# A change to a kernel

A Trainium2 kernel in raw Bass for eight cores. Each change is traced through the code before it is run; then its result is given, and at the end why.

## The inputs

From the reference program:

~~~python
kernel_name = 'mk_sandwich_d1_jaxref_r8_8caa69'
~~~

The reference program's inputs, by name, type and shape, before any split over the cores:

~~~text
L0_attn_x: float32 [16, 256, 128]
L0_attn_fw_in_w: float32 [512, 128]
L0_attn_fw_conv_w: float32 [256, 1, 4]
L0_attn_fw_conv_b: float32 [256]
L0_attn_fw_xproj_w: float32 [40, 256]
L0_attn_fw_dt_w: float32 [256, 8]
L0_attn_fw_dt_b: float32 [256]
L0_attn_fw_Alog: float32 [256, 16]
L0_attn_fw_Dp: float32 [256]
L0_attn_fw_out_w: float32 [128, 256]
L0_attn_bw_in_w: float32 [512, 128]
L0_attn_bw_conv_w: float32 [256, 1, 4]
L0_attn_bw_conv_b: float32 [256]
L0_attn_bw_xproj_w: float32 [40, 256]
L0_attn_bw_dt_w: float32 [256, 8]
L0_attn_bw_dt_b: float32 [256]
L0_attn_bw_Alog: float32 [256, 16]
L0_attn_bw_Dp: float32 [256]
L0_attn_bw_out_w: float32 [128, 256]
L0_attn_proj_w: float32 [128, 256]
L0_attn_proj_b: float32 [128]
L0_attn_ln_w: float32 [128]
L0_attn_ln_b: float32 [128]
L0_ffn_w1_w: float32 [512, 128]
L0_ffn_w1_s: float32 [512]
L0_ffn_w2_w: float32 [512, 128]
L0_ffn_w2_s: float32 [512]
L0_ffn_h1_w: float32 [512, 512]
L0_ffn_h1_s: float32 [512]
L0_ffn_h2_w: float32 [512, 512]
L0_ffn_h2_s: float32 [512]
L0_ffn_w3_w: float32 [128, 512]
L0_ffn_w3_s: float32 [128]
~~~

## The kernel

This version passes the check below. Parts that the changes do not touch are left out, as marked.

~~~python
import concourse.bass as bass
from concourse import mybir
from contextlib import ExitStack
CORES = 8
ALL_SEQS, L, C = 16, 256, 128
SEQS = ALL_SEQS // CORES
DI, NS, RANK, TAPS = 256, 16, 8, 4
HID = 512
NT = L // 128
DT = DI // 128
NQ = 2 * DT
NJ, DW = 4, 32
NK = NS // NJ
NR = 128 // DW
HL = L // 2
HT = HID // 128
EPS = 1e-5
SMALL = 2.0 ** -7
LEAST_A = 1e-18
FAR = 1e21
NDA = 3
NDB = 2
NEAR = 4
NG = 4
GT = L // NG
NREP = 2
NW = 3
TABLES = {"exp": 6, "silu": 18, "gelu": 10}
WARM = 4
WARM_UP = 10
NTAIL = 5
GROUPS = (((0,), (1,), (2, 3)), ((0, 1), (2, 3)))
def steps(text):
    return text.split()
ACT_RSTD = ("f0", "b0")
TILES = [(0, q, 0, L) for q in range(NQ)] + [(SEQS - 1, q, 0, HL) for q in range(DT)] \
    + [(SEQS - 1, q, 0, L) for q in range(DT, NQ)] + [(SEQS - 1, q, HL, HL) for q in range(DT)]
ALL_UNITS = NR * len(TILES)
ON_DVE = (ALL_UNITS - 2, ALL_UNITS - 1)
BACKS = ((0, (0, 1)), (1, (0,)), (1, (1,)))
ORDER = {
# ... lines 42 to 84 left out
    "pool": steps("f1:rstd p12 prod0 prod1 f0:du2 f0:mark2 prod2 prod3 prod4 prod5 prod6 prod7 prod8 prod9 prod10 "
# ... lines 86 to 88 left out
                   "b1:rstd_d b2:rstd_d"),
    "sp": steps("c00 cl00 ffn0 ffn1 ffn2 dstore01 rep1 ffn3 ffn4 dstore02 c01 rep2 cl01 affine rep3 c10 ffn5 ffn6 ffn7 "
                 "dstore10 rep4 c11 rep5 cl10 dstore12 cl11 ffn8 ffn9 rep6 rep7 rep8 rep9 out0 out1 out2"),
}
PE_ORDER = ORDER["pe"]
WARM = 5
STREAMS = ("f0", "f1", "b0", "b1", "b2")
def stream(step):
    if step[2:3] == ":":
        return step[:2]
    return "setup" if step in ("a_exp", "a_neg", "p12", "d_diag", "we", "fold", "w3", "taps", "tap_cols") else "scan"
def value(engine, step):
    mine = [s for s in ORDER[engine] if stream(s) == stream(step)]
    return mine.index(step) + 1
SHARED = [steps(r) for r in (
    "f0:in2 f0:in3", "f0:z0 f0:z1", "f0:z2 f0:z3", "f0:dt2 f0:dt3", "f1:in0 f1:in1", "f1:in2 f1:in3",
    "f1:z0 f1:z1", "f1:z2 f1:z3", "f1:dt0 f1:dt1", "f1:dt2 f1:dt3")] \
    + [[f"b0:{n}{m}", f"b0:{n}{m + 1}"] for n in ("a", "b", "h1_", "h2_") for m in range(0, HT, 2)] \
    + [[f"b1:{n}{m}" for m in range(HT)] for n in ("a", "b", "h1_", "h2_")]
def rounds_of(order):
    found = []
    for step in order:
        if not any(step in r for r in found):
            together = next((r for r in SHARED if step in r), [step])
            found.append(sorted(together, key=PE_ORDER.index))
    return found
BANK_ROUNDS = rounds_of([s.replace("early", "combine") for s in PE_ORDER
                         if s == "b2:early" or stream(s) not in ("setup", "scan", "b2")])
TAIL_ROUNDS = rounds_of([s for s in PE_ORDER if stream(s) == "b2" and s not in ("b2:early", "b2:combine")])
def bank_round(step):
    for rounds, banks in ((BANK_ROUNDS, NW), (TAIL_ROUNDS, NTAIL)):
        for i, r in enumerate(rounds):
            if step in r:
                return rounds, banks, i, r.index(step)
def filled(step):
    rounds, _, i, _ = bank_round(step)
    return rounds[i][-1]
def readers(step):
    s, name = step.split(":")
    n = name[-1]
    kind = name[:-1]
    if name[:4] == "warm":
        return []
    if name == "xT":
        return [("act", step)]
    if name == "combine":
        return [("act", f"{s}:x1")]
    if name == "w3":
        return [("dve", f"{s}:norm_d")]
    if kind == "dt":
        group = [g for g in GROUPS[int(s[1])] if int(n) in g][0]
        return [("dve", f"{s}:delta{group[0]}")]
    return {"in": [("dve", f"{s}:conv{n}")], "z": [("act", f"{s}:silu_z{n}")], "xd": [("act", f"{s}:xd{n}")],
            "bt": [("dve", f"{s}:diag{n}")],
            "dut": [("act", step)], "a": [("act", f"{s}:silu{n}")],
            "b": [("dve", f"{s}:mul{n}")], "h1_": [("act", f"{s}:gelu1_{n}")], "h2_": [("act", f"{s}:gelu2_{n}")]}[kind]
def unit(u):
    s, q, l, n = TILES[u // NR]
    return s, q, q // DT, u % NR, l, n
def on_pool(u):
    return u not in ON_DVE
def products_before(u, pool):
    return sum(on_pool(v) == pool for v in range(u))
def goes_on(u):
    return unit(u)[5] < L and unit(u)[4] == 0
def first_of(s, d):
    return min(u for u in range(ALL_UNITS) if unit(u)[0] == s and unit(u)[2] == d)
def build(nc, x, w, out):
    f32 = mybir.dt.float32
    ALU, ACT, AX = mybir.AluOpType, mybir.ActivationFunctionType, mybir.AxisListType
    c_dram = nc.dram_tensor("c_rows", (SEQS, 2, NS, L), f32).ap()
    delta_dram = nc.dram_tensor("delta_rows", (SEQS, NQ, DW, NR, L), f32).ap()
    x_seq = x.rearrange("s (h p) c -> s p h c", p=128)
    out_seq = out.rearrange("s (h p) c -> s p h c", p=128)
    with ExitStack() as ctx:
        def sb(name, shape, dtype=f32):
            return ctx.enter_context(nc.sbuf_tensor(name, shape, dtype))
        def sem(name):
            return ctx.enter_context(nc.semaphore(name))
        REP = sb("delta_rep", [128, NREP, NR, L])
        CR = sb("c_rep", [128, SEQS, 2, NK, L])
        DA = sb("decays", [128, NDA, NK * L])
        DG = sb("b_on_diagonals", [128, 2, NG, NS // 2, GT])
        DUT = sb("du_t", [128, NQ, NG, 128])
        PR = sb("prod", [128, 2, NR, NK, L])
        AR = sb("a_rep", [128, 2 * DT * NR, NK])
        HS = sb("state_between_stretches", [128, DT * NR, NK])
        XNT = sb("xn_t", [128, SEQS, L])
        U = sb("u", [128, SEQS, NQ, L])
        SZ = sb("silu_z", [128, SEQS, NQ, L])
        XD = sb("x_dbl", [128, SEQS, 2, L])
        RELU, EX, LN = (sb(n, [128, NQ, L]) for n in ("dt_relu", "exp_abs", "ln_exp"))
        big = sb("exp_is_large", [128, NQ, L], mybir.dt.uint8)
        DEL, DU = sb("delta", [128, SEQS, NQ, L]), sb("du", [128, NQ, L])
        X2T = sb("x2_t", [128, SEQS, L])
        first_ffn = sb("ffn_of_sequence_0", [128, 2, HT, L])
        second_ffn = sb("ffn_of_sequence_1", [128, 2, HT, L])
        XT, X1 = sb("x_tok", [128, SEQS, NT, C]), sb("x1", [128, SEQS, NT, C])
        TA = sb("normed", [128, SEQS, NT, C])
        ST, MV = sb("stats", [128, SEQS, 5, NT, 6]), sb("mean_var", [128, SEQS, 5, NT, 2])
        VE, RS = (sb(n, [128, SEQS, 5, NT]) for n in ("var_eps", "rstd"))
        ident, fold = sb("ident", [128, 128]), sb("fold", [128, DW])
        pick = sb("pick_channels_of_unit", [128, NEAR, NJ, DW])
        zeros = sb("zeros", [128, 128])
        eyes = sb("two_small_idents", [128, GT])
        mhalf, root, msmall = sb("minus_half", [128, NT]), sb("minus_root", [128, 1]), sb("minus_small", [128, 1])
        eps = sb("eps", [128, 1])
        lnw, lnb, pb, w3row = (sb(n, [128, C]) for n in ("lnw", "lnb", "proj_b_rows", "w3_s_rows"))
        n_in = sb("in_t", [128, 2, DI])
        tap_rows, tap_cols = sb("tap_rows", [2 * TAPS, DI]), sb("tap_columns", [128, DT, 2, TAPS])
        zT = sb("z_t", [128, NQ, 128])
        xpT = sb("xproj_t", [128, NQ, 128])
        dtT = sb("dt_t", [128, NQ, 128])
        P12, WE, DD = sb("proj_sum_t", [128, 128]), sb("w_eff", [128, NQ, C]), sb("d_diag", [128, NQ, 128])
        w1T, w2T = sb("w1_t", [128, HID]), sb("w2_t", [128, HID])
        h1T, h2T = sb("h1_t", [128, HT, HID]), sb("h2_t", [128, HT, HID])
        w3T = sb("w3_t", [128, HT, C])
        cols = sb("columns", [128, 3 * NQ + 4 * HT])
        cb, db, dp = (cols[:, NQ * i:NQ * (i + 1)] for i in range(3))
        s1c, s2c, h1c, h2c = (cols[:, 3 * NQ + HT * i:3 * NQ + HT * (i + 1)] for i in range(4))
        n_out = PR[:, 1, 1, 0:2, :].rearrange("p a (b c) -> p (a b) c", c=128)
        PT = PR[:, 1, 2, 0, :].rearrange("p (d c) -> p d c", d=2)
        FA, FG = ([v[:, i, :, :] for v in (first_ffn, second_ffn)] for i in range(2))
        over = FA[0]
        DB = [ctx.enter_context(nc.psum_tensor(f"dbu{i}", [128, NK, L], f32)) for i in range(NDB)]
        Y = ctx.enter_context(nc.psum_tensor("y", [128, 2, L], f32))
        BANKS = [ctx.enter_context(nc.psum_tensor(f"bank{i}", [128, 2, L], f32)) for i in range(NW)]
        TAIL_BANKS = [DB[i][:, 2 * h:2 * (h + 1), :] for h in (1, 0) for i in range(NDB)] + [Y]
        def psum(step):
            rounds, banks, i, place = bank_round(step)
            bank = (BANKS if rounds is BANK_ROUNDS else TAIL_BANKS)[i % banks]
            n = 2 * L if "rep_d" in step or "dut" in step else columns(step).stop - columns(step).start
            return bank[:, :, :].rearrange("p a l -> p (a l)")[:, n * place:n * (place + 1)]
        def squares(st, q):
            bank = bank_round(f"{st}:dt{q.start}")
            at = L * min(bank_round(f"{st}:dt{i}")[3] for i in range(q.start, q.stop))
            return BANKS[bank[2] % NW][:, :, :].rearrange("p a l -> p (a l)")[:, at:at + L * (q.stop - q.start)] \
                .rearrange("p (q l) -> p q l", l=L)
        def columns(step):
            if step[0] == "f":
                return slice(0, L)
            t = BACKS[int(step[1])][1]
            return slice(128 * t[0], 128 * (t[-1] + 1))
        def moments_of(step):
            ts = range(NT) if step[0] == "f" else BACKS[int(step[1])][1]
            return 0 if step[0] == "f" else 1 + "abcd".index(step[-1]), slice(ts[0], ts[-1] + 1)
        def aggregated(step):
            return step.replace("lvar", "aggr").replace("rstd", "aggr")
        def tokens(v):
            return v.rearrange("p (t c) -> p t c", c=C)
        def part(v, n):
            return v.rearrange("p k l -> p (k l)")[:, 0:NK * n].rearrange("p (k l) -> p k l", l=n)
        def decays(u):
            return DA[:, u % NDA, 0:NK * unit(u)[5]]
        def dbu(u):
            n = unit(u)[5]
            return flat(DB[u % NDB])[:, NK // 2 * (L - n):NK // 2 * (L + n)]
        def state(u):
            return part(PR[:, u // NR % 2, u % NR, :, :], unit(u)[5])
        def flat(v):
            return v[:, :, :].rearrange("p k l -> p (k l)")
        x_in = [sem(f"x_in{s}") for s in range(SEQS)]
        w_alog, w_cols, w_taps, w_in = sem("w_alog"), sem("w_cols"), sem("w_taps"), [sem("w_in0"), sem("w_in1")]
        padded, w_z = sem("padded"), sem("w_z")
        w_front, w_comb, w_w3, w_affine, w_ffn = (sem(n) for n in ("w_front", "w_comb", "w_w3", "w_affine", "w_ffn"))
        const_ok, zeros_ok, picked, eps_ok = sem("const_ok"), sem("zeros_ok"), sem("picked"), sem("eps_ok")
        TAKEN = {(e, k): sem(f"{e}_{k}") for e in ("pe", "act", "dve", "pool") for k in STREAMS + ("setup",)}
        dA_ready, dbu_ready = sem("dA_ready"), sem("dbu_ready")
        scan_done, prod_ready, state_kept = sem("scan_done"), sem("prod_ready"), sem("state_kept")
        pool_prod_ready = sem("pool_prod_ready")
        sums_done, gated = sem("sums_done"), sem("gated")
        rep_in = [sem(f"rep_in{i}") for i in range(NREP)]
        delta_out = [{g[0]: sem(f"delta_out{s}_{g[0]}") for g in GROUPS[s]} for s in range(SEQS)]
        c_out = [[sem(f"c_out{s}_{d}") for d in range(2)] for s in range(SEQS)]
        c_in = [[sem(f"c_in{s}_{d}") for d in range(2)] for s in range(SEQS)]
        out_done = sem("out_done")
        conv_part = sem("conv_part")
        def done(eng, engine, *steps_):
            eng.wait_ge(TAKEN[engine, stream(steps_[0])], max(value(engine, s) for s in steps_))
        def rep_ready(eng, u):
            n = u // NR
            if u < NEAR:
                done(eng, "pe", f"f0:rep_delta{u // 2}")
            elif u % NR == 0:
                eng.wait_ge(rep_in[n % NREP], 16 * NJ * ((n + 1) // NREP))
        def counts(engine, step):
            return TAKEN[engine, stream(step)]
        block = ctx.enter_context(nc.Block())
        @block.sync
        def _(sp):
            def load(dst, src, s_):
                sp.dma_start(dst, src).then_inc(s_, 16)
            def c_store(s, d):
                done(sp, "act", f"f{s}:xd{d}")
                sp.dma_start(c_dram[s, d], XD[RANK + NS:RANK + 2 * NS, s, d, :]).then_inc(c_out[s][d], 16)
            def c_load(s, d):
                sp.wait_ge(c_out[s][d], 16)
                for j in range(NJ):
                    rows = c_dram[s, d].rearrange("(m j) l -> j m l", j=NJ)[j:j + 1]
                    sp.dma_start(CR[DW * j:DW * (j + 1), s, d, :, :],
                                 rows.to_broadcast([DW, NK, L])).then_inc(c_in[s][d], 16)
            def delta_store(s, g):
                group = [t for t in GROUPS[s] if t[0] == g][0]
                q = slice(g, group[-1] + 1)
                done(sp, "dve" if s == 0 and g < DT else "pool", f"f{s}:mark{g}")
                for r in range(NR):
                    sp.dma_start(delta_dram[s, q, :, r].rearrange("q p l -> p q l"),
                                 DEL[DW * r:DW * (r + 1), s, q, :]).then_inc(delta_out[s][g], 16)
            def rep_load(n):
                s, q, _, _ = TILES[n]
                group = [g for g in GROUPS[s] if q in g][0]
                sp.wait_ge(delta_out[s][group[0]], 16 * NR)
                if n >= NREP:
                    sp.wait_ge(dA_ready, (n - NREP + 1) * NR)
                for j in range(NJ):
                    sp.dma_start(REP[DW * j:DW * (j + 1), n % NREP, :, :],
                                 delta_dram[s, q]) \
                        .then_inc(rep_in[n % NREP], 16)
            def ffn_load(i):
                if i:
                    sp.wait_ge(w_ffn, 16 * i)
                if i < 2:
                    load((w1T, w2T)[i][:, :], w[("w1_t", "w2_t")[i]], w_ffn)
                else:
                    k = (i - 2) % HT
                    load((h1T, h2T)[(i - 2) // HT][:, k, :], w[("h1_t", "h2_t")[(i - 2) // HT]][:, k, :], w_ffn)
            load(XT[:, 0, :, :], x_seq[0], x_in[0])
            load(n_in[:, 0, :], w["in_t"][:, 0, 0:DI], w_in[0])
            load(tap_rows[:, :], w["taps"].rearrange("a d (k c) -> (a d k) c", k=TAPS), w_taps)
            load(cols[:, :], w["columns"], w_cols)
            sp.wait_ge(padded, 2)
            load(xpT[:, :, 0:RANK + 2 * NS], w["xproj_t"], w_front)
            load(dtT[0:RANK, :, :], w["dt_t"], w_front)
            load(AR[:, :, :], w["a_log"], w_alog)
            load(n_in[:, 1, :], w["in_t"][:, 1, 0:DI], w_in[1])
            load(XT[:, 1, :, :], x_seq[1], x_in[1])
            load(zT[:, :, :].rearrange("p (d t) c -> p d (t c)", d=2), w["in_t"][:, :, DI:2 * DI], w_z)
            load(n_out, w["out_w"], w_comb)
            load(PT, w["proj_t"], w_comb)
            load(w3row[:, :], w["w3_s"].to_broadcast([128, C]), w_w3)
            load(w3T[:, :, :], w["w3_t"], w_w3)
            def out_store(b):
                s, ts = BACKS[b]
                done(sp, "dve", f"b{b}:res_d")
                t = slice(ts[0], ts[-1] + 1)
                sp.dma_start(out_seq[s][:, t, :], X1[:, s, t, :]).then_inc(out_done, 16)
            def take(step):
                if step == "affine":
                    load(lnw[:, :], w["ln_w"].to_broadcast([128, C]), w_affine)
                    load(lnb[:, :], w["ln_b"].to_broadcast([128, C]), w_affine)
                    load(pb[:, :], w["proj_b"].to_broadcast([128, C]), w_affine)
                elif step[:3] == "ffn":
                    ffn_load(int(step[3:]))
                elif step[:3] == "rep":
                    rep_load(int(step[3:]))
                elif step[:3] == "out":
                    out_store(int(step[3:]))
                else:
                    {"c": c_store, "cl": c_load, "dstore": delta_store}[step[:-2]](int(step[-2]), int(step[-1]))
            for step in ORDER["sp"]:
                take(step)
            sp.wait_ge(out_done, 16 * len(BACKS))
        @block.gpsimd
        def _(pool):
            def rstd(step):
                s = int(step[1]) if step[0] == "f" else BACKS[int(step[1])][0]
                n, t = moments_of(step)
                done(pool, "dve", step.replace("rstd", "var"))
                nc.gpsimd.tensor_tensor(RS[:, s, n, t], VE[:, s, n, t], mhalf[:, t], ALU.pow).then_inc(counts("pool", step), 1)
            def du(step):
                s, g = int(step[1]), [g for g in GROUPS[int(step[1])] if g[0] == int(step[-1])][0]
                q = slice(g[0], g[-1] + 1)
                done(pool, "dve", f"f{s}:delta{g[0]}")
                if s:
                    done(pool, "pe", *(f"f0:dut{i}" for i in g))
                nc.gpsimd.tensor_tensor(DU[:, q, :], DEL[:, s, q, :], U[:, s, q, :],
                                        ALU.mult).then_inc(counts("pool", step), 1)
            def mark(step):
                s, g = int(step[1]), [g for g in GROUPS[int(step[1])] if g[0] == int(step[-1])][0]
                first = 0 if g[0] < DT else L - 1
                done(pool, "pool", f"f{s}:du{g[0]}")
                nc.gpsimd.memset(DEL[:, s, g[0]:g[-1] + 1, first:first + 1], FAR).then_inc(counts("pool", step), 1)
            def sum_of_projections(step):
                pool.wait_ge(w_comb, 32)
                nc.gpsimd.tensor_tensor(P12[:, :], PT[:, 0, :], PT[:, 1, :], ALU.add).then_inc(counts("pool", step), 1)
            def scale_w3(step):
                pool.wait_ge(w_w3, 32)
                nc.gpsimd.tensor_tensor(w3T[:, :, :], w3T[:, :, :],
                                        w3row[:, :].rearrange("p (a c) -> p a c", a=1).to_broadcast([128, HT, C]),
                                        ALU.mult).then_inc(counts("pool", step), 1)
            def take(step):
                if step[:4] == "prod":
                    return product(int(step[4:]))
                name = step if step == "p12" else step.split(":")[-1].split("_")[0].rstrip("0123456789")
                {"rstd": rstd, "du": du, "mark": mark, "w": scale_w3, "p12": sum_of_projections}[name](step)
            def product(u):
                s, q, d, r, l, n = unit(u)
                if u == first_of(s, d):
                    pool.wait_ge(c_in[s][d], 16 * NJ)
                pool.wait_ge(scan_done, u + 1)
                if goes_on(u):
                    nc.gpsimd.tensor_copy(HS[:, NR * q + r, :], state(u)[:, :, n - 1]).then_inc(state_kept, 1)
                    pool.wait_ge(state_kept, sum(goes_on(v) for v in range(u + 1)))
                nc.gpsimd.tensor_tensor(state(u), state(u), CR[:, s, d, :, l:l + n], ALU.mult).then_inc(pool_prod_ready, 1)
            nc.gpsimd.memset(eps[:, :], EPS).then_inc(eps_ok, 1)
            nc.gpsimd.memset(mhalf[:, :], -0.5).then_inc(const_ok, 1)
            nc.gpsimd.memset(ident[:, :], 0.0).then_inc(const_ok, 1)
            pool.wait_ge(const_ok, 2)
            nc.gpsimd.affine_select(out=ident[:, :], in_=ident[:, :], compare_op=ALU.not_equal, fill=1.0,
                                    base=0, pattern=[[-1, 128]], channel_multiplier=1).then_inc(const_ok, 1)
            nc.gpsimd.memset(xpT[:, :, :], 0.0).then_inc(padded, 1)
            nc.gpsimd.memset(dtT[:, :, :], 0.0).then_inc(padded, 1)
            pool.wait_ge(const_ok, 3)
            for r in range(NEAR):
                i_ = nc.gpsimd.tensor_copy(pick[:, r, :, :], ident[:, DW * r:DW * (r + 1)]
                                           .rearrange("p (a d) -> p a d", a=1).to_broadcast([128, NJ, DW]))
            i_.then_inc(picked, 1)
            nc.gpsimd.tensor_tensor(eyes[:, :], ident[:, 0:GT], ident[:, GT:128], ALU.add).then_inc(picked, 1)
            nc.gpsimd.memset(root[:, :], -(3.0 ** 0.5) / 4)
            pool.wait_ge(picked, 2)
            nc.gpsimd.memset(msmall[:, :], -SMALL).then_inc(const_ok, 1)
            for step in ORDER["pool"]:
                take(step)
        @block.scalar
        def _(act):
            act_fn = nc.scalar.activation
            def load_tables(of):
                nc.scalar.add_instruction(mybir.InstLoadActFuncSet(
                    act_func_set_id=TABLES[of], name=nc.get_next_instruction_name(), engine=nc.scalar.engine, ins=[], outs=[]))
            def group(s, n):
                g = [g for g in GROUPS[s] if g[0] == n][0]
                return slice(g[0], g[-1] + 1)
            def made(step):
                done(act, "pe", filled(step))
            def take(step):
                if step[:6] == "tables":
                    return load_tables(step.split("_")[1])
                if step[:5] == "decay":
                    return decay(int(step[5:]))
                sem_ = counts("act", step)
                if step == "a_exp":
                    act.wait_ge(w_alog, 16)
                    act_fn(AR[:, :, :], AR[:, :, :], ACT.Exp).then_inc(sem_, 1)
                    return
                st, name = step.split(":")
                s = int(st[1]) if st[0] == "f" else BACKS[int(st[1])][0]
                n = int(name[-1]) if name[-1].isdigit() else None
                kind = name[:-1]
                if name[:4] in ("lvar", "rstd"):
                    i, t = moments_of(step)
                    if name[:4] == "lvar":
                        done(act, "dve", aggregated(step))
                        act.wait_ge(eps_ok, 1)
                        act_fn(VE[:, s, i, t], MV[:, s, i, t, 1], ACT.Ln, bias=eps[:, 0:1]).then_inc(sem_, 1)
                    else:
                        done(act, "act", step.replace("rstd", "lvar"))
                        act_fn(RS[:, s, i, t], VE[:, s, i, t], ACT.Exp, scale=-0.5).then_inc(sem_, 1)
                elif name == "x1":
                    done(act, "dve", f"{st}:norm_c")
                    t = BACKS[int(st[1])][1]
                    act_fn(X1[:, s, t[0]:t[-1] + 1, :], tokens(psum(f"{st}:combine")), ACT.Copy).then_inc(sem_, 1)
                elif st[0] == "f" and name == "xT":
                    made(step)
                    act_fn(XNT[:, s, :], psum(step), ACT.Copy).then_inc(sem_, 1)
                elif kind == "silu_u":
                    done(act, "dve", f"{st}:conv{n}")
                    act.wait_ge(w_cols, 16)
                    act_fn(U[:, s, n, :], U[:, s, n, :], ACT.Silu, bias=cb[:, n:n + 1]).then_inc(sem_, 1)
                elif kind == "silu_z":
                    made(f"{st}:z{n}")
                    act_fn(SZ[:, s, n, :], psum(f"{st}:z{n}"), ACT.Silu).then_inc(sem_, 1)
# ... lines 460 to 509 left out
            def decay(u):
                s, q, d, r, l, n = unit(u)
                done(act, "dve", "a_neg")
                rep_ready(act, u)
                if u >= NDA:
                    act.wait_ge(scan_done, u - NDA + 1)
                delta_ = psum(f"f0:rep_delta{u // 2}")[:, L * (u % 2):L * (u % 2 + 1)] if u < NEAR else REP[:, u // NR % NREP, r, l:l + n]
                for k in range(NK):
                    i_ = act_fn(decays(u)[:, n * k:n * (k + 1)], delta_,
                                ACT.Exp, scale=AR[:, NR * q + r, k:k + 1])
                i_.then_inc(dA_ready, 1)
# ... lines 521 to 524 left out
        def _(dve):
            def norm_of(step):
                st, name = step.split(":")
                b, n = int(st[1]), name[-1]
                if st[0] == "f":
                    return b, 0, [(t, XT[:, b, t, :]) for t in range(NT)], None
                s, ts = BACKS[b]
                if n in "ad":
                    made = f"{st}:combine" if n == "a" else f"{st}:w3"
                    return s, 1 + "abcd".index(n), [(t, tokens(psum(made))[:, i, :]) for i, t in enumerate(ts)], ("pe", made)
                made = ("dve", f"{st}:affine" if n == "b" else f"{st}:res_b")
                return s, 1 + "abcd".index(n), [(t, tokens(psum(f"{st}:combine"))[:, i, :]) for i, t in enumerate(ts)], made
            def stats(step):
                s, n, tiles, made = norm_of(step)
                if made:
                    done(dve, *made)
                else:
                    dve.wait_ge(x_in[s], 16)
                for t, src in tiles:
                    i_ = nc.vector.bn_stats(ST[:, s, n, t, :], src)
                i_.then_inc(counts("dve", step), 1)
            def aggr(step):
                s, n, tiles, _ = norm_of(step)
                done(dve, "dve", step.replace("aggr", "stats"))
                for t, _ in tiles:
                    i_ = nc.vector.bn_aggr(MV[:, s, n, t, :], ST[:, s, n, t, :])
                i_.then_inc(counts("dve", step), 1)
            def var(step):
                s, n, tiles, _ = norm_of(step)
                t = slice(tiles[0][0], tiles[-1][0] + 1)
                done(dve, "dve", step.replace("var", "aggr"))
                nc.vector.tensor_scalar(VE[:, s, n, t], MV[:, s, n, t, 1], EPS, None, ALU.add).then_inc(counts("dve", step), 1)
            def norm(step):
                s, n, tiles, _ = norm_of(step)
                done(dve, "act" if step[:2] in ACT_RSTD else "pool", step.replace("norm", "rstd"))
                for t, src in tiles:
                    i_ = nc.vector.tensor_scalar(TA[:, s, t, :], src, MV[:, s, n, t, 0:1], RS[:, s, n, t:t + 1],
                                                 ALU.subtract, ALU.mult)
                i_.then_inc(counts("dve", step), 1)
            def centre(step):
                s, n, tiles, _ = norm_of(step[:3] + "norm_a")
                dve.wait_ge(w_affine, 48)
                done(dve, "dve", step[:3] + "aggr_a")
                for t, src in tiles:
                    i_ = nc.vector.scalar_tensor_tensor(src, src, MV[:, s, n, t, 0:1], lnw[:, :],
                                                        ALU.subtract, ALU.mult)
                i_.then_inc(counts("dve", step), 1)
            def affine(step):
                s, n, tiles, _ = norm_of(step[:3] + "norm_a")
                done(dve, "dve", step[:3] + "centre")
                done(dve, "act" if step[:2] in ACT_RSTD else "pool", step[:3] + "rstd_a")
                for t, src in tiles:
                    i_ = nc.vector.scalar_tensor_tensor(src, src, RS[:, s, n, t:t + 1], lnb[:, :],
                                                        ALU.mult, ALU.add)
                i_.then_inc(counts("dve", step), 1)
            def residual(step):
                s, ts = BACKS[int(step[1])]
                t = slice(ts[0], ts[-1] + 1)
                done(dve, "dve", step.replace("res", "norm"))
                if step[-1] == "b":
                    to, other = tokens(psum(step[:3] + "combine")), XT
                else:
                    done(dve, "act", step[:3] + "x1")
                    to, other = X1[:, s, t, :], X1
                nc.vector.tensor_tensor(to, TA[:, s, t, :], other[:, s, t, :], ALU.add).then_inc(counts("dve", step), 1)
# ... lines 590 to 635 left out
            def diagonals(step):
                st, s, n = step[:2], int(step[1]), int(step[-1])
                done(dve, "pe", f"{st}:bt{n}")
                dve.wait_ge(picked, 2)
                if s:
                    dve.wait_ge(dbu_ready, NR * DT * (n + 1))
                by = [128, NG * NS // 2, GT]
                nc.vector.tensor_tensor(DG[:, n, :, :, :].rearrange("p g m t -> p (g m) t"),
                                        eyes[:, :].rearrange("p (a t) -> p a t", a=1).to_broadcast(by),
                                        psum(f"{st}:bt{n}")[:, 0:NG * NS // 2].rearrange("p (m a) -> p m a", a=1).to_broadcast(by),
                                        ALU.mult).then_inc(counts("dve", step), 1)
            def multiply(step):
                st, m = step[:2], int(step[-1])
                done(dve, "pe", filled(f"{st}:b{m}"))
                done(dve, "act", f"{st}:silu{m}")
                h_ = FA[BACKS[int(st[1])][0]][:, m, columns(step)]
                nc.vector.scalar_tensor_tensor(h_, psum(f"{st}:b{m}"), s2c[:, m:m + 1], h_, ALU.mult, ALU.mult).then_inc(counts("dve", step), 1)
            def gate(step):
                i = int(step[-1])
                s, q, l, n = TILES[i]
                done(dve, "act", f"f{s}:silu_z{q}")
                dve.wait_ge(sums_done, i + 1)
                nc.vector.tensor_tensor(SZ[:, s, q, l:l + n], Y[:, 0, 0:n], SZ[:, s, q, l:l + n], ALU.mult).then_inc(gated, 1)
# ... lines 659 to 698 left out
            def scan(u):
# ... lines 700 to 707 left out
                if l:
                    dve.wait_ge(state_kept, len([v for v in range(ALL_UNITS) if goes_on(v)]))
                    for k in range(NK):
                        t = slice(n * k, n * (k + 1))
# ... lines 712 to 719 left out
            def product(u):
                s, q, d, r, l, n = unit(u)
                dve.wait_ge(c_in[s][d], 16 * NJ)
                dve.wait_ge(scan_done, u + 1)
                nc.vector.tensor_tensor(state(u), state(u), CR[:, s, d, :, l:l + n], ALU.mult).then_inc(prod_ready, 1)
# ... lines 725 to 728 left out
        def _(pe):
            mm = nc.tensor.matmul
            def free(step):
                rounds, banks, i, place = bank_round(step)
                if i >= banks and place == 0:
                    for earlier in rounds[i - banks]:
                        if "rep_delta" in earlier:
                            pe.wait_ge(dA_ready, 2 * int(earlier[-1]) + 2)
                        else:
                            for reader in readers(earlier):
                                done(pe, *reader)
            def combine(b, qs, first, last):
                s, ts = BACKS[b]
                o = psum(f"b{b}:combine")
                for i, t in enumerate(ts):
                    tok = slice(128 * t, 128 * (t + 1))
                    if first:
                        mm(o[:, C * i:C * (i + 1)], XNT[:, s, tok], P12[:, :], start=(i == 0), stop=False)
                        mm(o[:, C * i:C * (i + 1)], ident[:, :], pb[:, :], start=False, stop=False)
                    for q in qs:
                        i_ = mm(o[:, C * i:C * (i + 1)], SZ[:, s, q, tok], WE[:, q, :], start=False,
                                stop=(last and q == qs[-1] and i == len(ts) - 1))
                return i_
            def keep_warm():
                for _ in range(WARM):
                    mm(flat(DB[1])[:, 0:DI], ident[:, :], n_in[:, 0, 0:DI], start=True, stop=True)
            def delta_b_u(u):
                s, q, d, r, l, n = unit(u)
                if u == 1:
                    done(pe, "dve", "we")
                if u >= NDB:
                    pe.wait_ge(scan_done, u - NDB + 1)
                if r == 0:
                    done(pe, "act", f"f{s}:dut{q}")
                if u == first_of(s, d):
                    done(pe, "dve", f"f{s}:diag{d}")
                at = NK // 2 * (L - n)
                for g in range(l // GT, (l + n) // GT):
                    for j in range(NJ):
                        for h in range(2):
                            rows = slice(GT * h, GT * (h + 1))
                            o = flat(DB[u % NDB])[DW * j:DW * (j + 1), at + NK // 2 * n * h:at + NK // 2 * n * (h + 1)]
                            o = o.rearrange("p (k l) -> p k l", l=n)[:, :, GT * g - l:GT * (g + 1) - l]
                            i_ = mm(o, DUT[rows, q, g, DW * r:DW * (r + 1)], DG[rows, d, g, j:NS // 2:NJ, :],
                                    start=True, stop=True)
                i_.then_inc(dbu_ready, 1)
            def sums(i):
                s, q, l, n = TILES[i]
                if i >= 1:
                    pe.wait_ge(gated, i)
                done(pe, "act", f"f{s}:silu_u{q}")
                done(pe, "dve", "d_diag")
                for r in range(NR):
                    c = slice(DW * r, DW * (r + 1))
                    mm(Y[c, 0, 0:n], DD[:, q, c], U[:, s, q, l:l + n], start=True, stop=False)
                if products_before(NR * (i + 1), False):
                    pe.wait_ge(prod_ready, products_before(NR * (i + 1), False))
                pe.wait_ge(pool_prod_ready, products_before(NR * (i + 1), True))
                for k in range(NK):
                    for r in range(NR):
                        i_ = mm(Y[DW * r:DW * (r + 1), 0, 0:n], fold[:, :], part(PR[:, i % 2, r, :, :], n)[:, k, :],
                                start=False, stop=(k == NK - 1))
                i_.then_inc(sums_done, 1)
            def take(step):
                if step == "warm":
                    return keep_warm()
                if step[:4] == "sums":
                    return sums(int(step[4:]))
                if step[:3] == "dbu":
                    return delta_b_u(int(step[3:]))
                sem_ = counts("pe", step)
                if step == "taps":
                    pe.wait_ge(w_taps, 16)
                    pe.wait_ge(const_ok, 3)
                    for t in range(DT):
                        n = 2 * TAPS
                        i_ = nc.tensor.transpose(DB[0][:, 0, n * t:n * (t + 1)], tap_rows[:, 128 * t:128 * (t + 1)], ident[0:n, 0:n])
                    i_.then_inc(sem_, 1)
                    return
                if step == "we":
                    pe.wait_ge(w_comb, 32)
                    for q in range(NQ):
                        i_ = mm(DB[1][:, q // 2, C * (q % 2):C * (q % 2 + 1)], n_out[:, q, :], PT[:, q // DT, :],
                                start=(q == 0), stop=(q == NQ - 1))
                    i_.then_inc(sem_, 1)
                    return
                st, name = step.split(":")
                s = int(st[1])
                n = int(name[-1]) if name[-1].isdigit() else None
                kind = name if n is None or name == "w3" else name[:-1]
                if kind == "early":
                    free(f"{st}:combine")
                    done(pe, "dve", "we")
                    done(pe, "pool", "p12")
                    pe.wait_ge(w_affine, 48)
                    pe.wait_ge(gated, len(TILES) - 1)
                    combine(s, [2, 3, 0], True, False).then_inc(sem_, 1)
                    return
                if step != "b2:combine":
                    free(step)
                o = psum(step)
                if kind == "warm":
                    for _ in range(WARM):
                        i_ = mm(o[:, 0:128], zeros[:, :], zeros[:, :], start=True, stop=True)
                elif kind == "xT":
                    done(pe, "dve", f"{st}:norm" + ("_c" if st[0] == "b" else ""))
                    pe.wait_ge(const_ok, 3)
                    sq, ts = BACKS[s] if st[0] == "b" else (s, range(NT))
                    for i, t in enumerate(ts):
                        i_ = nc.tensor.transpose(o[:, 128 * i:128 * (i + 1)], TA[:, sq, t, :], ident[:, :])
                elif kind == "rep_delta":
                    pe.wait_ge(picked, 1)
                    done(pe, "dve", "f0:mark0")
                    for r in range(2):
                        i_ = mm(o[:, L * r:L * (r + 1)], pick[:, 2 * n + r, :, :].rearrange("p j d -> p (j d)"),
                                DEL[:, 0, 0, :], start=(r == 0), stop=(r == 1))
                elif kind == "bt":
                    pe.wait_ge(w_front, 32)
                    done(pe, "act", *(f"{st}:silu_u{DT * n + t}" for t in range(DT)))
                    for g in range(NG):
                        for t in range(DT):
                            for i in range(128 // DW):
                                b = RANK + NS // 2 * (DW * i // GT)
                                i_ = mm(o[DW * i:DW * (i + 1), NS // 2 * g:NS // 2 * (g + 1)],
                                        U[:, s, DT * n + t, GT * g + DW * i % GT:][:, 0:DW], xpT[:, DT * n + t, b:b + NS // 2],
                                        start=(t == 0), stop=(t == DT - 1))
                elif kind == "dut":
                    g = [g for g in GROUPS[s] if n in g][0]
                    done(pe, "dve" if s == 0 and n < DT else "pool", f"{st}:du{g[0]}")
                    pe.wait_ge(const_ok, 3)
                    for g in range(NG):
                        for i in range(128 // DW):
                            i_ = mm(o[DW * i:DW * (i + 1), 128 * g:128 * (g + 1)], DU[:, n, GT * g + DW * i % GT:][:, 0:DW],
                                    ident[:, :], start=True, stop=True)
                elif kind == "in":
                    d, t = n // DT, n % DT
                    done(pe, "act", f"{st}:xT")
                    pe.wait_ge(w_in[d], 16)
                    i_ = mm(o, n_in[:, d, 128 * t:128 * (t + 1)], XNT[:, s, :], start=True, stop=True)
                elif kind == "z":
                    done(pe, "act", f"{st}:xT")
                    pe.wait_ge(w_z, 16)
                    i_ = mm(o, zT[:, n, :], XNT[:, s, :], start=True, stop=True)
                elif kind == "xd":
                    pe.wait_ge(w_front, 32)
                    done(pe, "act", *(f"{st}:silu_u{DT * n + t}" for t in range(DT)))
                    for t in range(DT):
                        i_ = mm(o, xpT[:, DT * n + t, :], U[:, s, DT * n + t, :],
                                start=(t == 0), stop=(t == DT - 1))
                elif kind == "dt":
                    done(pe, "act", f"{st}:xd{n // DT}")
                    i_ = mm(o, dtT[:, n, :], XD[:, s, n // DT, :], start=True, stop=True)
                elif kind == "combine":
                    pe.wait_ge(w_affine, 48)
                    done(pe, "dve", "we")
                    done(pe, "pool", "p12")
                    pe.wait_ge(gated, (NQ, len(TILES) - 2, len(TILES))[s])
                    i_ = combine(s, [1], False, True) if s == 2 else combine(s, range(NQ), True, True)
                elif kind in ("a", "b"):
                    pe.wait_ge(w_ffn, 16 * (2 + 2 * HT))
                    done(pe, "act", f"{st}:xT")
                    if s == 2:
                        pe.wait_ge(scan_done, ALL_UNITS)
                        pe.wait_ge(gated, len(TILES))
                    i_ = mm(o, {"a": w1T, "b": w2T}[kind][:, 128 * n:128 * (n + 1)], X2T[:, BACKS[int(step[1])][0], columns(step)],
                            start=True, stop=True)
                elif kind in ("h1_", "h2_"):
                    w_, src = {"h1_": (h1T, FA[BACKS[s][0]]), "h2_": (h2T, FG[BACKS[s][0]])}[kind]
                    made, of = {"h1_": ("dve", "mul"), "h2_": ("act", "gelu1_")}[kind]
                    done(pe, made, *(f"{st}:{of}{k}" for k in range(HT)))
                    for k in range(HT):
                        i_ = mm(o, w_[:, k, 128 * n:128 * (n + 1)], src[:, k, columns(step)], start=(k == 0), stop=(k == HT - 1))
                elif kind == "w3":
                    done(pe, "pool", "w3")
                    for k in range(HT):
                        done(pe, "act", f"{st}:gelu2_{k}")
                        for i, t in enumerate(BACKS[s][1]):
                            i_ = mm(o[:, C * i:C * (i + 1)], FA[BACKS[s][0]][:, k, 128 * t:128 * (t + 1)], w3T[:, k, :],
                                    start=(k == 0 and i == 0), stop=(k == HT - 1 and i == len(BACKS[s][1]) - 1))
                i_.then_inc(sem_, 1)
            def warm_up(n):
                for _ in range(n):
                    mm(BANKS[NW - 1][:, 0, 0:128], zeros[:, :], zeros[:, :], start=True, stop=True)
            pe.wait_ge(zeros_ok, 1)
            warm_up(WARM_UP)
            for step in PE_ORDER:
                take(step)
                if step == "f0:xT":
                    warm_up(2)
def kernel(L0_attn_x, L0_attn_proj_w, L0_attn_proj_b, L0_attn_ln_w, L0_attn_ln_b, **rest):
    import numpy as _np
    import concourse.bacc as _bacc
    from concourse import mybir as _mybir
    from concourse.bass_utils import run_bass_kernel_spmd as _run
    def both(name):
        return _np.stack([_np.asarray(rest[f"L0_attn_{d}_{name}"]) for d in ("fw", "bw")])
    def ffn(name):
        return _np.asarray(rest[f"L0_ffn_{name}"])
    def columns(v):
        return v.reshape(-1, 128).T
    def rows_on_partitions(w_t):
        return w_t.reshape(-1, 128, w_t.shape[-1]).transpose(1, 0, 2)
    laid = {
        "x": _np.asarray(L0_attn_x),
        "in_t": both("in_w").transpose(2, 0, 1),
        "taps": both("conv_w")[:, :, 0, :].transpose(0, 2, 1).reshape(1, 2, -1),
        "xproj_t": rows_on_partitions(both("xproj_w").transpose(0, 2, 1).reshape(2 * DI, -1)),
        "dt_t": both("dt_w").transpose(2, 0, 1).reshape(RANK, NQ, 128),
        "a_log": both("Alog").reshape(2, DI // DW, DW, NK, NJ).transpose(4, 2, 0, 1, 3).reshape(128, -1, NK),
        "columns": _np.concatenate([columns(v) for v in (both("conv_b"), both("dt_b"), both("Dp"), ffn("w1_s"),
                                                         ffn("w2_s"), ffn("h1_s"), ffn("h2_s"))], axis=1),
        "out_w": both("out_w").transpose(1, 0, 2).reshape(128, NQ, 128),
        "proj_t": _np.asarray(L0_attn_proj_w).T.reshape(2, C, C).transpose(1, 0, 2),
        "proj_b": _np.asarray(L0_attn_proj_b).reshape(1, C),
        "ln_w": _np.asarray(L0_attn_ln_w).reshape(1, C),
        "ln_b": _np.asarray(L0_attn_ln_b).reshape(1, C),
        "w1_t": ffn("w1_w").T, "w2_t": ffn("w2_w").T,
        "h1_t": rows_on_partitions(ffn("h1_w").T), "h2_t": rows_on_partitions(ffn("h2_w").T),
        "w3_t": rows_on_partitions(ffn("w3_w").T), "w3_s": ffn("w3_s").reshape(1, C),
    }
    nc = _bacc.Bacc("TRN2", target_bir_lowering=False, num_devices=1)
    arrays, args = [{} for _ in range(CORES)], {}
    for name, a in laid.items():
        shares = _np.split(a, CORES) if name == "x" else [a] * CORES
        for core, share in enumerate(shares):
            arrays[core][f"in_{name}_dram"] = _np.ascontiguousarray(share)
        args[name] = nc.dram_tensor(f"in_{name}_dram", shares[0].shape, _mybir.dt.from_np(a.dtype), kind="ExternalInput").ap()
    out = nc.dram_tensor("out_0_dram", (SEQS, L, C), _mybir.dt.float32, kind="ExternalOutput").ap()
    build(nc, args.pop("x"), args, out)
    r = _run(nc, arrays, core_ids=list(range(CORES)))
    return _np.concatenate([r.results[core]["out_0_dram"] for core in range(CORES)], axis=0)
~~~

## The check

Each version is built for the chip and then run in the instruction-level simulator with its race detector on. The run must end, and the outputs must be finite and agree with the reference within bounds. A version can fail by a data race, a semaphore race, a deadlock, NaN or inf, wrong values, a read of memory that it has not written, or a refusal by the build. The simulator fills memory that was never written with NaN and refuses most reads of bytes that still belong to an earlier tile.

## Change 1, to the kernel above

~~~diff
--- before.py
+++ after.py
@@ -283,6 +283,7 @@
                 sp.dma_start(c_dram[s, d], XD[RANK + NS:RANK + 2 * NS, s, d, :]).then_inc(c_out[s][d], 16)
             def c_load(s, d):
                 sp.wait_ge(c_out[s][d], 16)
+                two_at_a_time(c_in[s][d], 16 * NJ)
                 for j in range(NJ):
                     rows = c_dram[s, d].rearrange("(m j) l -> j m l", j=NJ)[j:j + 1]
                     sp.dma_start(CR[DW * j:DW * (j + 1), s, d, :, :],
@@ -300,13 +301,18 @@
                 sp.wait_ge(delta_out[s][group[0]], 16 * NR)
                 if n >= NREP:
                     sp.wait_ge(dA_ready, (n - NREP + 1) * NR)
+                two_at_a_time(rep_in[n % NREP], 16 * NJ * ((n + 1) // NREP))
                 for j in range(NJ):
                     sp.dma_start(REP[DW * j:DW * (j + 1), n % NREP, :, :],
                                  delta_dram[s, q]) \
                         .then_inc(rep_in[n % NREP], 16)
+            in_flight = []
+            def two_at_a_time(landed, count):
+                if len(in_flight) == 2:
+                    sp.wait_ge(*in_flight.pop(0))
+                in_flight.append((landed, count))
             def ffn_load(i):
-                if i:
-                    sp.wait_ge(w_ffn, 16 * i)
+                two_at_a_time(w_ffn, 16 * (i + 1))
                 if i < 2:
                     load((w1T, w2T)[i][:, :], w[("w1_t", "w2_t")[i]], w_ffn)
                 else:
~~~

### Trace

1. The diff, hunk by hunk.
 - `c_load`: adds `two_at_a_time(c_in[s][d], 16 * NJ)` before four DMAs into `CR`.
 - `rep_load`: adds `two_at_a_time(rep_in[n % NREP], 16 * NJ * ((n + 1) // NREP))` before four DMAs into `REP`.
 - New Python list `in_flight` and helper: with two entries held, SP waits for the oldest, then appends the new one.
 - `ffn_load`: `if i: sp.wait_ge(w_ffn, 16 * i)` is removed; `two_at_a_time(w_ffn, 16 * (i + 1))` takes its place. No shape or address changes.

2. Is the helper defined before use? `in_flight` and `two_at_a_time` are defined after `c_load` and `rep_load` but before the loop `for step in ORDER["sp"]`. The closures resolve at the call, so this closes.

3. Can the new waits deadlock? Every entry is appended just before its own DMAs are issued, and is popped only by a later step. When SP reaches the wait, those DMAs have already been issued and need nothing more from SP. For c loads the count is 16*4 = 64, which four DMAs supply. For `rep1` the count is 64*((1+1)//2) = 64 on `rep_in[1]`. `rep2` gives 64*(3//2) = 64 on `rep_in[0]`, `rep3` gives 128 on `rep_in[1]`, and `rep9` gives 64*5 = 320 on `rep_in[1]`, after loads 1, 3, 5, 7 and 9. All counts are reachable. No cycle arises.

4. Do the rep waits remain unambiguous? `rep3` shares `rep_in[1]` with `rep1`. Before issuing, `rep3` meets `sp.wait_ge(dA_ready, (n - NREP + 1) * NR)`, which is 16. That requires decay 15, and ACT's decay 8 had waited for `rep_in[1]` at 64. Load 1 is therefore fully landed before load 3 starts. For `rep9` the value is 64, covering decay 63 of tile 7. The same argument holds, so a popped rep count always means all increments issued so far. These close, as do the c loads, each with its own semaphore and full total.

5. Now `w_ffn`, by hand along the SP order `c00 cl00 ffn0 ffn1 ffn2 dstore01 rep1 ffn3 ffn4`.
 - `cl00`: the list becomes [(c_in00, 64)].
 - `ffn0`: length 1, no wait; list [(c_in00, 64), (w_ffn, 16)]; the load of `w1T` is issued, +16.
 - `ffn1`: length 2, SP waits `c_in00 >= 64`; list [(w_ffn, 16), (w_ffn, 32)]; the load of `w2T` is issued, +16 on the same semaphore. Nothing has waited for `ffn0`.
 - `ffn2`: SP executes `wait_ge(w_ffn, 16)` with `ffn0` and `ffn1` both possibly in flight.

6. Does 16 there identify `ffn0`? Each DMA adds its 16 from up to 16 engines finishing independently. The Trainium skill's DMA page states that two DMAs in flight sharing one semaphore let a wait pass before the earlier has landed, since the later one's early completions fill the count, and that completion is not FIFO per issuing engine. Thus the 16 can be made of increments from `ffn1`, or a mixture. Being on the same SP queue does not order them. The removed line had waited for 16 between these two loads, which made each value unique.

7. Middle of the order. At `rep1` the pop is (w_ffn, 32), by then with loads 0 to 2 issued, so the 32 can be met partly by `ffn2`. `ffn3` pops (w_ffn, 48) with three loads issued: a full total. `ffn4` pops `rep_in[1]` at 64. `rep2` then pops (w_ffn, 64) with five loads issued, total 80, again ambiguous. The fault is repeated, not confined to one place.

8. Does the ambiguity corrupt weights? Each ffn load writes its own tensor or slice once. The PE consumer waits `16 * (2 + 2 * HT)` = 160, the total of ten loads, so the matmuls read landed weights. No data race or wrong value follows; the intermediate SP waits only throttle.

9. Other `w_ffn` uses at the end: `ffn8`, `ffn9` raise the total to 160, and `rep6`, `rep7` pop leftover entries. Pending rep entries after `rep9` need no wait, since ACT waits for the data. The other reused destination, `REP`, keeps its `dA_ready` guard.

10. Forecast: the data path holds, but `wait_ge(w_ffn, 16)` ahead of `ffn2` can be met by increments of two unordered DMAs. That is a property of the program on every schedule, and the check names it as a semaphore race even though the result would be finite and right. The race detector is expected to stop there.

Verdict before the run: it fails with a semaphore race (chance of passing: 7 in 100).

### Result

The version failed with a semaphore race.

~~~text
SemaphoreRace: SP (I-78) waits for semaphore $113 w_ffn >= 16, which can be met by SP (I-74) (incremented it to 16) and also by SP (I-76) (incremented it to 32): on hardware the wait may pass after either.
~~~

## Trying a fix

Steps 5 to 7 found this: I-78 is the wait ahead of `ffn2`, I-74 and I-76 are the loads of `ffn0` and `ffn1`, both on `w_ffn`. Two alternating semaphores supply separate counters for the `ffn` loads in flight together at every later pop and keep the overlap.

~~~diff
--- before.py
+++ after.py
@@ -251,5 +251,6 @@
         w_alog, w_cols, w_taps, w_in = sem("w_alog"), sem("w_cols"), sem("w_taps"), [sem("w_in0"), sem("w_in1")]
         padded, w_z = sem("padded"), sem("w_z")
-        w_front, w_comb, w_w3, w_affine, w_ffn = (sem(n) for n in ("w_front", "w_comb", "w_w3", "w_affine", "w_ffn"))
+        w_front, w_comb, w_w3, w_affine = (sem(n) for n in ("w_front", "w_comb", "w_w3", "w_affine"))
+        w_ffn = [sem(f"w_ffn{i}") for i in range(2)]
         const_ok, zeros_ok, picked, eps_ok = sem("const_ok"), sem("zeros_ok"), sem("picked"), sem("eps_ok")
         TAKEN = {(e, k): sem(f"{e}_{k}") for e in ("pe", "act", "dve", "pool") for k in STREAMS + ("setup",)}
@@ -313,10 +314,10 @@
                 in_flight.append((landed, count))
             def ffn_load(i):
-                two_at_a_time(w_ffn, 16 * (i + 1))
+                two_at_a_time(w_ffn[i % 2], 16 * (i // 2 + 1))
                 if i < 2:
-                    load((w1T, w2T)[i][:, :], w[("w1_t", "w2_t")[i]], w_ffn)
+                    load((w1T, w2T)[i][:, :], w[("w1_t", "w2_t")[i]], w_ffn[i % 2])
                 else:
                     k = (i - 2) % HT
-                    load((h1T, h2T)[(i - 2) // HT][:, k, :], w[("h1_t", "h2_t")[(i - 2) // HT]][:, k, :], w_ffn)
+                    load((h1T, h2T)[(i - 2) // HT][:, k, :], w[("h1_t", "h2_t")[(i - 2) // HT]][:, k, :], w_ffn[i % 2])
             load(XT[:, 0, :, :], x_seq[0], x_in[0])
             load(n_in[:, 0, :], w["in_t"][:, 0, 0:DI], w_in[0])
@@ -892,5 +893,6 @@
                     i_ = combine(s, [1], False, True) if s == 2 else combine(s, range(NQ), True, True)
                 elif kind in ("a", "b"):
-                    pe.wait_ge(w_ffn, 16 * (2 + 2 * HT))
+                    for landed in w_ffn:
+                        pe.wait_ge(landed, 16 * (1 + HT))
                     done(pe, "act", f"{st}:xT")
                     if s == 2:
~~~

Load i of the ffn series is popped no later than the entry of load i + 2, so each semaphore has at most one load in flight and every popped count is its full issued total. Ten loads give 80 on each, which PE awaits on both. The risks are one more semaphore and a left-out line that uses `w_ffn` as a single semaphore; neither seems likely, since only PE reads these weights. Chance of passing: 92 in 100.

The patched version passed the check.

The run passed, so each SP pop and PE's two waits at 80 are unambiguous to the check; the patched version was not run on a chip. The patch cures the fault, keeps two steps in flight, and gives up one more semaphore. The forecast guessed that no left-out line uses `w_ffn` as a single semaphore, and the pass fits that guess. The later pops had no run of their own.

## Why change 1 failed

The deciding rule is in the message and in the Trainium skill's DMA page: the engines finish independently, so two DMAs in flight on one semaphore can fill each other's count. In the passing kernel `if i: sp.wait_ge(w_ffn, 16 * i)` let one load at a time touch it.

On a chip the early wait could really pass, but the printed code shows no data harm: every load fills its own tensor or slice, and PE waited for the full 160 before using them. Only the limit of two in flight would loosen.

The trace in hindsight. The forecast of the trace was right. Steps 5 and 6 decided it, and step 8 rightly separated it from data corruption.

Step 4 is false in its numbers, though its conclusion holds. "which is 16": `(3 - 2 + 1) * NR` is 8, as `NR` is 4. "requires decay 15": it requires decays up to 7. "ACT's decay 8 had waited for `rep_in[1]`": decay 4 did; decay 8 waits on `rep_in[0]`. "For `rep9` the value is 64, covering decay 63": it is 32, covering decay 31 of tile 7.

The message settles the wait of 16. The later ambiguous pops, such as 32 at `rep1` and 64 at `rep2`, were not run to a report; the patched version has none of them.

To carry over. When a one-at-a-time chain of DMAs on one semaphore is loosened to allow two in flight, list at each intermediate wait every increment already issued on that semaphore: a wait below their total can be met by the wrong DMA, unless each increment that it does not count is ordered after those that it counts.
